# A change to a kernel

A Trainium2 kernel in raw Bass. Each change is traced through the code before it is run; then its result is given, and at the end why.

## The inputs

The reference program's inputs, by name, type and shape:

~~~text
L0_attn_hidden_states: float32 [2, 512, 256]
L0_attn_Wq: float32 [256, 2048]
L0_attn_Wk: float32 [256, 2048]
L0_attn_Wv: float32 [256, 2048]
L0_attn_Wo: float32 [2048, 256]
L0_attn_bo: float32 [256]
L0_ffn_router_w: float32 [256, 8]
L0_ffn_gate_w: float32 [8, 256, 256]
L0_ffn_up_w: float32 [8, 256, 256]
L0_ffn_down_w: float32 [8, 256, 256]
L0_ffn_shared_gate_w: float32 [256, 256]
L0_ffn_shared_up_w: float32 [256, 256]
L0_ffn_shared_down_w: float32 [256, 256]
L1_attn_Wqkv: float32 [256, 384]
L1_attn_bqkv: float32 [384]
L1_attn_Wo: float32 [256, 256]
L1_attn_bo: float32 [256]
L1_ffn_router_w: float32 [256, 8]
L1_ffn_gate_w: float32 [8, 256, 256]
L1_ffn_up_w: float32 [8, 256, 256]
L1_ffn_down_w: float32 [8, 256, 256]
L1_ffn_shared_gate_w: float32 [256, 256]
L1_ffn_shared_up_w: float32 [256, 256]
L1_ffn_shared_down_w: float32 [256, 256]
~~~

## The kernel

This version passes the check below. Parts that the changes do not touch are left out, as marked.

~~~python
from contextlib import ExitStack
import concourse.bass as bass
from concourse import mybir
F32 = mybir.dt.float32
F32R = mybir.dt.float32r
BF16 = mybir.dt.bfloat16
I32 = mybir.dt.int32
U32 = mybir.dt.uint32
ALU = mybir.AluOpType
ACT = mybir.ActivationFunctionType
AX = mybir.AxisListType
P = 128
B, S, D = 2, 512, 256
NT = B * S // P
TB = S // P
KC = D // P
EPS = 1e-5
INNER = 2048
SL = 512
NS = INNER // SL
CH = SL // P
HC = 64
E, F = 8, 256
FC = F // P
NR = NT + E - 1
NSF = 4
NU = NT + NR
def routed(u):
    return u - NSF if NSF <= u < NSF + NR else None
def shared_tile(u):
    return u if u < NSF else u - NR
NQ, NKV, HD = 32, 8, 8
GH = NQ // NKV
QKV = HD * (NQ + 2 * NKV)
KEND = HD * (NQ + NKV)
HW = 64
MAXAT = 6 * HD
VW = 32
NG = B * NKV
SCALE = float(1.0 / HD ** 0.5)
def build(nc, a, out, phases=4):
    ctx = ExitStack()
    with ctx:
        def sem(name):
            return ctx.enter_context(nc.semaphore(name))
        arena_at = [0]
        names = {}
        def at(name, shape, dt, where):
            n = 1
            for d in shape[1:]:
                n *= d
            size = n * (2 if dt == BF16 else 4)
            t = nc.alloc_sbuf_tensor_at(name, shape, dt, offset=where[0])
            where[0] += (size + 31) // 32 * 32
            assert where[0] <= LIMIT, (name, where[0], LIMIT, here[0])
            return t
        base = nc.sbuf_base
        LIMIT = nc.sbuf_usable_end
        fence = ctx.enter_context(nc.sbuf_tensor("arena", [P, (LIMIT - base - 256) // 4], F32))
        here = [(base + 31) // 32 * 32]
        x = at("x", [P, NT, D], F32, here)
        in_xn = [here[0]]
        xn = at("xn", [P, NT, D], F32, here)
        in_xT = [here[0]]
        xT = at("xT", [P, KC, B * S], F32, here)
        in_y, l1_in_y = [here[0]], [here[0]]
        y = at("y", [P, NT, D], F32, here)
        ident = at("ident", [P, P], F32, here)
        identb = at("identb", [P, P], BF16, here)
        ones = at("ones", [P, P], F32, here)
        onesb = at("onesb", [P, P], BF16, here)
        below = at("below", [P, P], BF16, here)
        same_head = at("same_head", [P, P], F32, here)
        pick_r = at("pick_r", [P, CH, P], F32R, here)
        up_to = at("up_to", [P, E, E], F32, here)
        rows_at = at("rows_at", [P, NT], F32, here)
        tile_no = at("tile_no", [P, 16], F32, here)
        rank_key = at("rank_key", [P, E], F32, here)
        mhalf = at("mhalf", [P, NT], F32, here)
        stat = at("stat", [P, NT, 6], F32, here)
        mv = at("mv", [P, NT, 2], F32, here)
        var = [at(f"var{i}", [P, NT], F32, here) for i in range(2)]
        nmean = [at(f"nmean{i}", [P, NT], F32, here) for i in range(2)]
        rstd = [at(f"rstd{i}", [P, NT], F32, here) for i in range(2)]
        shift = [at(f"shift{i}", [P, NT], F32, here) for i in range(2)]
        bo0 = at("bo0", [P, D], F32, here)
        bo1 = at("bo1", [P, D], F32, here)
        zeros = at("zeros", [P, D], F32, here)
        router = [at(f"router{l}", [P, KC, 32], F32, here) for l in range(2)]
        shared_gu = at("shared_gu", [P, KC, 2 * F], F32, here)
        shared_d = at("shared_d", [P, FC, D], F32, here)
        l0 = [here[0]]
        xT_hi = at("xT_hi", [P, KC, B * S], F32R, in_xT)
        xT_lo = at("xT_lo", [P, KC, B * S], F32R, in_y)
# ... lines 95 to 106 left out
        kv = [at(f"kv{b}", [P, CH, P], F32, l0) for b in range(B)]
        pick = at("pick", [P, CH, P], F32, in_kv)
        kvo_hi = [at(f"kvo_hi{b}", [P, CH, D], F32R, l0) for b in range(B)]
        kvo_lo = [at(f"kvo_lo{b}", [P, CH, D], F32R, l0) for b in range(B)]
        ksum = at("ksum", [P, SL], F32, in_xn)
        ksum_t = at("ksum_t", [P, 2, SL], F32, l0)
        nk = [at(f"nk{b}", [P, CH * 34], F32, l0) for b in range(B)]
        rec = at("rec", [P, P], F32, in_xn)
        rec_hi = [at(f"rec_hi{b}", [P, SL], F32R, w) for b, w in enumerate((in_xn, l0))]
        rec_lo = [at(f"rec_lo{b}", [P, SL], F32R, w) for b, w in enumerate((in_xn, l0))]
        me = [here[0]]
        w_gu = at("w_gu", [P, E, KC, 2 * F], F32, me)
        in_wd = me[0]
        w_d = at("w_d", [P, E, FC, D], F32, me)
        y_shared = at("y_shared", [P, NT, D], F32, me)
        xg = [at(f"xg{i}", [P, D], F32, me) for i in range(4)]
        xgT = [at(f"xgT{i}", [P, KC, P], F32, me) for i in range(2)]
        sg = [at(f"sg{i}", [P, F], F32, me) for i in range(2)]
        h = [at(f"h{i}", [P, F], F32, me) for i in range(2)]
        hT = [at(f"hT{i}", [P, FC, P], F32, me) for i in range(2)]
        yr = [at(f"yr{i}", [P, D], F32, me) for i in range(4)]
        lgT = at("lgT", [P, 2 * P], F32, me)
# ... lines 129 to 141 left out
        slot = at("slot", [P, NT], U32, me)
# ... lines 143 to 160 left out
        bqkv = at("bqkv", [P, QKV], F32, l1)
        wqkv = at("wqkv", [P, KC, QKV], F32, l1)
        wo1 = at("wo1", [P, KC, D], F32, l1)
# ... lines 164 to 167 left out
        rest, ks = [rest0, rest1], [ks0, ks1]
        qT1 = [at(f"qT1_{i}", [P, 2, S], BF16, l1_in_y) for i in range(2)]
        qT2 = [at(f"qT2_{i}", [P, 2, S], BF16, l1_in_y) for i in range(2)]
        att = xn
        psum = ctx.enter_context(nc.psum_tensor("psum", [P, 8 * 512], F32))
        ps = [psum[:, i * 512:(i + 1) * 512] for i in range(8)]
        sorted_x = [nc.dram_tensor(f"sorted_x{l}", [NR * P, D], F32).ap() for l in range(2)]
        sorted_y = [nc.dram_tensor(f"sorted_y{l}", [NR * P, D], F32).ap() for l in range(2)]
        x_loaded = sem("x_loaded")
        small_loaded = sem("small_loaded")
        consts = sem("consts")
        const_casts = sem("const_casts")
        zeroed = sem("zeroed")
        var_ready, rstd_ready = ([sem(f"{n}_{of}") for of in "xy"] for n in ("var_ready", "rstd_ready"))
        dve_chain = sem("dve_chain")
        xn_ready, xT_made, xT_ready = sem("xn_ready"), sem("xT_made"), sem("xT_ready")
        x_summed = sem("x_summed")
        last_summed = sem("last_summed")
        stored = sem("stored")
        w_loaded = {n: sem(f"w_loaded_{n}") for n in ("k", "q", "v", "o")}
        w_hi_ready, w_lo_ready = ({n: sem(f"w_{p}_{n}") for n in "kq"} for p in ("hi", "lo"))
        split_hi, split_lo, xT_lo_ready = sem("split_hi"), sem("split_lo"), sem("xT_lo_ready")
        product = sem("product")
# ... lines 191 to 199 left out
        def trio(name):
            return [sem(f"{name}{l}") for l in range(2)]
        moe_w, shared_w = trio("moe_w"), trio("shared_w")
        lgT_ready, logits_made, hot_ready, rank_made = trio("lgT_ready"), trio("logits_made"), trio("hot_ready"), trio("rank_made")
        rank_read, logits_read = trio("rank_read"), trio("logits_read")
        slot_ready, expert_ready = trio("slot_ready"), trio("expert_ready")
        best_ready, score_ready, scaled = trio("best_ready"), trio("score_ready"), trio("scaled")
        scattered = trio("scattered")
        xg_loaded = [[sem(f"xg_loaded{l}_{i}") for i in range(4)] for l in range(2)]
        xgT_made, xgT_ready = trio("xgT_made"), trio("xgT_ready")
        gu_made, silu_ready, h_ready = trio("gu_made"), trio("silu_ready"), trio("h_ready")
        hT_made, hT_ready, d_made, yr_ready = trio("hT_made"), trio("hT_ready"), trio("d_made"), trio("yr_ready")
        yr_stored = [[sem(f"yr_stored{l}_{i}") for i in range(4)] for l in range(2)]
        gathered = [[sem(f"gathered{l}_{t}") for t in range(NT)] for l in range(2)]
        qkv_made, qkv_ready, turn_copied = (sem(n) for n in ("qkv_made", "qkv_ready", "turn_copied"))
        q_stacked, k_stacked = trio("q_stacked"), trio("k_stacked")
        ks0_consts, l1_consts, l1_loaded, part_ready = sem("ks0_consts"), sem("l1_consts"), sem("l1_loaded"), sem("part_ready")
        turned = sem("turned")
        s1_made, max_read, max_ready = sem("s1_made"), sem("max_read"), sem("max_ready")
        s2_made, exp_ready = sem("s2_made"), sem("exp_ready")
# ... lines 220 to 223 left out
        def split_mm(o, lhs, rhs, start, stop, **kw):
            nc.tensor.matmul(o, lhs[0], rhs[0], start=start, stop=False, **kw)
            nc.tensor.matmul(o, lhs[0], rhs[1], start=False, stop=False, **kw)
            return nc.tensor.matmul(o, lhs[1], rhs[0], start=False, stop=stop, **kw)
        HEAD = [("Q", 0, j) for j in range(2, CH)] + [("G", 0, c) for c in range(KC)] + [("S", 0, 0)]
        HEAD += [("KV", 0, 0)] + [("G", 1, c) for c in range(KC)] + [("N", 0, 0)]
        HEAD += [("Q", 1, 0), ("Q", 1, 1), ("S", 1, 0), ("Q", 1, 2), ("Q", 1, 3), ("KV", 1, 0), ("N", 1, 0)]
        TAIL = [("BC", 0, 0), ("KVO", 0, 0), ("K+", 0, 0), ("BC", 0, 1), ("KVO", 0, 1), ("K+", 0, 1), ("BC", 0, 2),
# ... lines 232 to 235 left out
        STREAM = [(0, ("K", b, t)) for b in range(B) for t in range(TB)] + [(0, ("Q", 0, j)) for j in range(2)]
# ... lines 237 to 240 left out
        PRODUCTS = [x_ for x_ in STREAM if x_[1][0] != "OUT"]
        BY_ACT = [x_ for x_ in PRODUCTS if x_[1][0] in ("K", "G", "Q", "KVO")]
        BY_DVE = [x_ for x_ in PRODUCTS if x_[1][0] in ("K", "S", "KV", "N", "KVO", "BC")]
        BANKS = 4
        def made(s, n):
            return PRODUCTS.index((s, n)) + 1
        def act_through(s, n):
            return BY_ACT.index((s, n)) + 1
        def dve_through(s, n):
            return BY_DVE.index((s, n)) + 1
        def bank(s, n):
            return ps[PRODUCTS.index((s, n)) % BANKS]
        acc = [[ps[4 + 2 * b + i] for i in range(2)] for b in range(B)]
        NORMS = 8
        def load(eng, dst, src, s):
            return eng.dma_start(dst, src).then_inc(s, 16)
        def sync_program(sp):
# ... lines 258 to 275 left out
                if s:
                    sp.wait_ge(product, made(s - 1, ("KVO", 1, 1)))
                load(sp, stage["o"][:], rows[:, s * CH:(s + 1) * CH, :], w_loaded["o"])
                if s == 1:
                    small_loads(sp)
            for p in range(1, phases):
                if p == 2:
                    load(sp, wqkv[:], a["L1_attn_Wqkv"].rearrange("(c p) n -> p c n", p=P), l1_loaded)
                    load(sp, bqkv[:], a["L1_attn_bqkv"].partition_broadcast(P), l1_loaded)
                    load(sp, wo1[:], a["L1_attn_Wo"].rearrange("(c p) n -> p c n", p=P), l1_loaded)
                else:
                    sp_moe(sp, p // 2)
            for t in range(NT):
                sp.wait_ge(x_summed, (phases - 1) * NT + t + 1)
                sp.dma_start(out.rearrange("b (t p) d -> p (b t) d", p=P)[:, t, :], x[:, t, :]).then_inc(stored, 16)
            sp.wait_ge(stored, 16 * NT)
        def small_loads(sp):
            for dst, name in ((bo0, "L0_attn_bo"), (bo1, "L1_attn_bo")):
                load(sp, dst[:], a[name].partition_broadcast(P), small_loaded)
            sp.wait_ge(consts, N_CONSTS)
            for l in range(2):
                load(sp, router[l][:, :, 0:E], a[f"L{l}_ffn_router_w"].rearrange("(c p) n -> p c n", p=P), small_loaded)
            for l in range(2):
                for i in range(NR):
                    load(sp, sorted_x[l][i * P:(i + 1) * P, :], zeros[:], zeroed)
        SMALL = 16 * 4
        def shared_loads(sp, l):
            pre = f"L{l}_ffn_"
            if l:
                sp.wait_ge(gu_made[0], NU)
                sp.wait_ge(d_made[0], NU)
            for i, n in enumerate(("gate", "up")):
                load(sp, shared_gu[:, :, i * F:(i + 1) * F], a[f"{pre}shared_{n}_w"].rearrange("(c p) f -> p c f", p=P),
                     shared_w[l])
            load(sp, shared_d[:], a[f"{pre}shared_down_w"].rearrange("(c p) f -> p c f", p=P), shared_w[l])
        def sp_moe(sp, l):
            pre = f"L{l}_ffn_"
            shared_loads(sp, l)
            sp.wait_ge(y_ready, (2 * l + 1) * NT)
            for e in range(E):
                for i, n in enumerate(("gate", "up")):
                    load(sp, w_gu[:, e, :, i * F:(i + 1) * F], a[f"{pre}{n}_w"][e].rearrange("(c p) f -> p c f", p=P),
                         moe_w[l])
                load(sp, w_d[:, e], a[f"{pre}down_w"][e].rearrange("(c p) f -> p c f", p=P), moe_w[l])
            sp.wait_ge(scattered[l], 16 * NT)
            def fetch(r):
                if r >= 4:
                    sp.wait_ge(xgT_made[l], r - 3)
                load(sp, xg[r % 4][:], sorted_x[l][r * P:(r + 1) * P, :], xg_loaded[l][r % 4])
            for r in range(NR + 5):
                if r < NR:
                    fetch(r)
                if r >= 5:
                    o = r - 5
                    sp.wait_ge(yr_ready[l], NSF + o + 1)
                    load(sp, sorted_y[l][o * P:(o + 1) * P, :], yr[o % 4][:], yr_stored[l][o % 4])
        N_CONSTS = 13
        def gpsimd_program(pool):
            g = nc.gpsimd
            count = [0]
            def link(ins):
                count[0] += 1
                ins.then_inc(pool_chain, 1)
                pool.wait_ge(pool_chain, count[0])
            def weight_lo(n, s):
                full, hi, lo = {"k": (wk_f, wk_hi, wk_lo), "q": (wq_f, wq_hi, wq_lo)}[n]
                if s:
                    pool.wait_ge(product, made(s - 1, (n.upper(), 1, TB - 1)))
                pool.wait_ge(w_hi_ready[n], s + 1)
                g.tensor_tensor(lo[:], full[:], hi[:].bitcast(F32), ALU.subtract).then_inc(w_lo_ready[n], 1)
            g.memset(zeros[:], 0.0).then_inc(consts, 1)
            g.memset(ones[:], 1.0).then_inc(consts, 1)
            g.memset(mhalf[:], -0.5).then_inc(consts, 1)
            link(g.memset(ident[:], 0.0))
            g.affine_select(out=ident[:], in_=ident[:], compare_op=ALU.not_equal, fill=1.0, base=0,
                            pattern=[[-1, P]], channel_multiplier=1).then_inc(consts, 1)
            for half in range(2):
                pool_rstd(pool, 0, 0, half)
            weight_lo("k", 0)
            weight_lo("q", 0)
            link(g.memset(below[:], 1.0))
            g.affine_select(out=below[:], in_=below[:], compare_op=ALU.is_gt, fill=0.0, base=0,
                            pattern=[[1, P]], channel_multiplier=-1).then_inc(consts, 1)
            link(g.memset(pick[:], 0.0))
            for t in range(TB):
                ins = g.affine_select(out=pick[:], in_=pick[:], compare_op=ALU.not_equal, fill=1.0, base=-32 * t,
                                      pattern=[[-2, CH], [-1, 2], [0, P // 2]], channel_multiplier=1)
                if t < TB - 1:
                    link(ins)
            ins.then_inc(consts, 1)
            link(g.memset(up_to[:], 1.0))
            g.affine_select(out=up_to[:], in_=up_to[:], compare_op=ALU.is_ge, fill=0.0, base=0,
                            pattern=[[1, E], [-1, E]], channel_multiplier=0).then_inc(consts, 1)
            kw = dict(channel_multiplier=0, allow_small_or_imprecise_dtypes=True)
            g.iota(rows_at[:], pattern=[[P, NT]], base=0, **kw).then_inc(consts, 1)
            g.iota(tile_no[:], pattern=[[1, 16]], base=0, **kw).then_inc(consts, 1)
            g.iota(rank_key[:], pattern=[[-1, E]], base=E, **kw).then_inc(consts, 1)
            g.memset(onesb[:], 1.0).then_inc(consts, 1)
            for l in range(2):
                g.memset(router[l][:], 0.0).then_inc(consts, 1)
            pool_l0(pool, link, weight_lo)
            for p in range(1, phases):
                norms = [(1, p - 1, 0), (1, p - 1, 1), (0, p, 0), (0, p, 1)]
                for of, block_, half in norms if p != 3 else [norms[i] for i in (0, 2, 1, 3)]:
                    pool_rstd(pool, of, block_, half)
                if p == 2:
                    pool_l1_loop(pool, link)
                if p != 2:
                    pool_moe(pool, p // 2)
            for half in range(2):
                pool_rstd(pool, 1, phases - 1, half)
        def pool_rstd(pool, of, p, half):
            sl = slice(half * TB, (half + 1) * TB)
            n = 2 * p + half
            pool.wait_ge(consts, 3)
            pool.wait_ge(var_ready[of], 2 * (n + 1))
            nc.gpsimd.tensor_tensor(rstd[of][:, sl], var[of][:, sl], mhalf[:, sl], ALU.pow).then_inc(rstd_ready[of], 1)
            pool.wait_ge(rstd_ready[of], 2 * n + 1)
            nc.gpsimd.tensor_tensor(shift[of][:, sl], nmean[of][:, sl], rstd[of][:, sl],
                                    ALU.mult).then_inc(rstd_ready[of], 1)
        def pool_l1(pool):
            g = nc.gpsimd
            g.memset(vals[:], 0.0).then_inc(l1_consts, 1)
            g.memset(ks[1][:].bitcast(F32), 0.0).then_inc(l1_consts, 1)
            for b in range(B):
                g.memset(qs[b][:, :, :, MAXAT:HW].bitcast(F32), 0.0).then_inc(l1_consts, 1)
            pool.wait_ge(l1_consts, 4)
            for ver in range(2):
                at_ = ver * HW + MAXAT
                g.memset(ks[1][:, :, :, ver, at_:at_ + 3], 1.0).then_inc(l1_consts, 1)
            g.memset(vals[:, :, :, HD:HD + 1], 1.0).then_inc(l1_consts, 1)
        def pool_l0(pool, link, weight_lo):
            g = nc.gpsimd
            for half in range(2):
                sl = slice(half * TB, (half + 1) * TB)
                pool.wait_ge(split_hi, half + 1)
                g.tensor_tensor(xn_lo[:, sl], xn[:, sl], xn_hi[:, sl].bitcast(F32), ALU.subtract).then_inc(split_lo, 1)
            pool.wait_ge(split_lo, 2)
            for b in range(B):
                for zero in (nk[b], rec_hi[b], rec_lo[b]):
                    g.memset(zero[:].bitcast(F32), 0.0).then_inc(rec_zeroed, 1)
            for s in range(NS):
                for b in range(B):
                    pool.wait_ge(dve_done, dve_through(s, ("K", b, TB - 1)))
                    hi, lo = k_hi[b][:].bitcast(F32), k_lo[b][:].bitcast(F32)
                    if s or b:
                        pool.wait_ge(product, made(s, ("S", 0, 0)) if b else made(s - 1, ("S", 1, 0)))
                    link(g.tensor_tensor(ksum_t[:], hi[:, 0:2], hi[:, 2:4], ALU.add))
                    link(g.tensor_tensor(rest_of(lo)[0], lo[:, 0], lo[:, 1], ALU.add))
# ... lines 425 to 429 left out
                    weight_lo("k", s + 1)
                    weight_lo("q", s + 1)
        def rest_of(_):
            return [ksum[:]]
        def pool_moe(pool, l):
            g = nc.gpsimd
            pool.wait_ge(zeroed, 16 * 2 * NR)
            pool.wait_ge(slot_ready[l], 1)
            for t in range(NT):
                pool.wait_ge(scaled[l], t + 1)
                g.indirect_dma_start(sorted_x[l][:, :], bass.IndirectOffsetOnAxis(ap=slot[:, t:t + 1], axis=0),
                                     xn[:, t, :], None).then_inc(scattered[l], 16)
            if l == 0 and phases > 2:
                pool_l1(pool)
            for i in range(4):
                n = len([r for r in range(NR) if r % 4 == i])
                pool.wait_ge(yr_stored[l][i], 16 * n)
            for t in range(NT):
                g.indirect_dma_start(y[:, t, :], None, sorted_y[l][:, :],
                                     bass.IndirectOffsetOnAxis(ap=slot[:, t:t + 1], axis=0)).then_inc(gathered[l][t], 16)
        def vector_program(dve):
            v = nc.vector
            count = [0]
            def link(ins):
                count[0] += 1
                ins.then_inc(dve_chain, 1)
                dve.wait_ge(dve_chain, count[0])
            def mark(ins):
                count[0] += 1
                ins.then_inc(dve_chain, 1)
            def settle():
                dve.wait_ge(dve_chain, count[0])
            dve.wait_ge(consts, 4)
            v.tensor_copy(identb[:], ident[:]).then_inc(const_casts, 1)
            for i in range(2):
                for j in range(2):
                    v.memset(same_head[i * HC:(i + 1) * HC, j * HC:(j + 1) * HC], float(i == j)).then_inc(const_casts, 1)
            def stats(src, half, make=None, y_before=0):
                of = int(src is y)
                tiles = range(half * TB, (half + 1) * TB)
# ... lines 470 to 479 left out
                sl = slice(half * TB, (half + 1) * TB)
                v.tensor_scalar(var[of][:, sl], mv[:, sl, 1], EPS, None, ALU.add).then_inc(var_ready[of], 1)
                v.tensor_scalar(nmean[of][:, sl], mv[:, sl, 0], -1.0, None, ALU.mult).then_inc(var_ready[of], 1)
            def close_y(p, half, make_y):
                stats(y, half, make_y, p * NT)
# ... lines 485 to 498 left out
            def residual(p, make_y):
                if p == 2:
                    close_y(p, 1, make_y)
                    close_x(p, 1)
                else:
                    for half in range(2):
                        close_y(p, half, make_y)
                    for half in range(2):
                        close_x(p, half)
            def turn_lo(i):
                dve.wait_ge(xT_ready, i + 1)
                cols = slice(i * 256, (i + 1) * 256)
                v.tensor_tensor(xT_lo[:, :, cols], ps[4 + i][:].rearrange("p (c n) -> p c n", c=KC),
                                xT_hi[:, :, cols].bitcast(F32), ALU.subtract).then_inc(xT_lo_ready, 1)
# ... lines 513 to 523 left out
            def l0_y(t):
                dve.wait_ge(out_done, t // TB + 1)
                v.tensor_tensor(y[:, t, :], acc[t // TB][t % TB // 2][:, t % 2 * D:(t % 2 + 1) * D], bo0[:],
                                ALU.add).then_inc(y_ready, 1)
# ... lines 528 to 533 left out
            def q_low(s, b, j):
                dve.wait_ge(q_hi_ready, (s * B + b) * CH + j + 1)
                v.tensor_tensor(q_lo[b][:, j], q[b][:, j], q_hi[b][:, j].bitcast(F32), ALU.subtract).then_inc(q_lo_ready, 1)
# ... lines 537 to 583 left out
        def dve_moe(dve, link, l):
# ... lines 585 to 613 left out
            link(v.tensor_reduce(slot_f[:], place[:], AX.X, ALU.add))
            v.tensor_copy(slot[:], slot_f[:]).then_inc(slot_ready[l], 1)
            dve.wait_ge(score_ready[l], 1)
            for t in range(NT):
                v.tensor_scalar(xn[:, t, :], xn[:, t, :], score[:, t:t + 1], None, ALU.mult).then_inc(scaled[l], 1)
            link(v.tensor_tensor(past[:], tile_no[:].unsqueeze(2).to_broadcast([P, 16, E]),
                                 tiles_end[:].unsqueeze(1).to_broadcast([P, 16, E]), ALU.is_ge))
# ... lines 621 to 623 left out
            for i in range(NU + 2):
# ... lines 625 to 629 left out
                if i >= 2:
# ... lines 631 to 633 left out
                    if r is not None and r >= 4:
                        dve.wait_ge(yr_stored[l][r % 4], 16 * (r // 4))
                    dst = y_shared[:, shared_tile(u), :] if r is None else yr[r % 4][:]
                    v.tensor_copy(dst, ps[6 + u % 2][:, 0:D]).then_inc(yr_ready[l], 1)
            dve.wait_ge(yr_ready[l], NU)
            def moe_y(t):
                dve.wait_ge(gathered[l][t], 16)
                v.tensor_tensor(y[:, t, :], y[:, t, :], y_shared[:, t, :], ALU.add).then_inc(y_ready, 1)
            return moe_y
        def scalar_program(act):
            def turn(p, i):
                act.wait_ge(xT_made, 4 * p + i + 1)
                cols = slice(i * 256, (i + 1) * 256)
                dst = xT_hi if p == 0 else xT
                nc.scalar.activation(dst[:, :, cols], ps[i if p else 4 + i][:].rearrange("p (c n) -> p c n", c=KC),
                                     ACT.Copy).then_inc(xT_ready, 1)
            def weight_hi(n, s):
                full, hi = {"k": (wk_f, wk_hi), "q": (wq_f, wq_hi)}[n]
                if s:
                    act.wait_ge(product, made(s - 1, (n.upper(), 1, TB - 1)))
                    act.wait_ge(w_lo_ready[n], s)
                act.wait_ge(w_loaded[n], 16 * (s + 1))
                nc.scalar.activation(hi[:], full[:], ACT.Copy).then_inc(w_hi_ready[n], 1)
            def normalise(p):
                for half in range(2):
                    if p == 0 and half == 1:
                        weight_hi("k", 0)
                    act.wait_ge(rstd_ready[0], 2 * (2 * p + half + 1))
                    for t in range(half * TB, (half + 1) * TB):
                        nc.scalar.activation(xn[:, t, :], x[:, t, :], ACT.Identity, bias=shift[0][:, t:t + 1],
                                             scale=rstd[0][:, t:t + 1]).then_inc(xn_ready, 1)
                    turn(p, 2 * half)
                    turn(p, 2 * half + 1)
            def complete(p):
                for t in range(NT):
                    if p == phases - 1:
                        act.wait_ge(last_summed, t + 1)
                        act.wait_ge(rstd_ready[1], 2 * (2 * p + t // TB + 1))
                    nc.scalar.activation(x[:, t, :], x[:, t, :], ACT.Identity,
                                         bias=shift[1][:, t:t + 1]).then_inc(x_summed, 1)
            normalise(0)
            weight_hi("q", 0)
            for s, n in PRODUCTS:
                kind, b, i = n
                pt = bank(s, n)
                if (s, n) in BY_ACT:
# ... lines 680 to 686 left out
                    elif kind == "Q":
                        if s:
                            act.wait_ge(q_lo_ready, ((s - 1) * B + b) * CH + i + 1)
                        nc.scalar.activation(q[b][:, i], pt[:], ACT.Relu).then_inc(act_done, 1)
                    else:
# ... lines 692 to 700 left out
            for p in range(1, phases):
# ... lines 702 to 704 left out
                    act_l1(act)
                else:
                    act_moe(act, p // 2)
                if p == 1 and phases > 2:
                    act.wait_ge(gu_made[0], NU)
                    nc.scalar.activation(ks0[:].bitcast(F32).rearrange("p t g v n -> p (t g v n)").rearrange(
                        "p (r d) -> p r d", d=D), zeros[:].unsqueeze(1).to_broadcast([P, TB * NKV * P // D, D]),
                        ACT.Copy).then_inc(ks0_consts, 1)
                    act.wait_ge(ks0_consts, 1)
                    for ver in range(2):
                        at_ = ver * HW + MAXAT
                        nc.scalar.activation(ks0[:, :, :, ver, at_:at_ + 3], ones[:, 0:TB * NKV * 3].rearrange(
                            "p (t g i) -> p t g i", t=TB, g=NKV), ACT.Copy).then_inc(ks0_consts, 1)
            complete(phases - 1)
        def act_moe(act, l):
            act.wait_ge(best_ready[l], 1)
            nc.scalar.activation(score[:], best[:], ACT.Sigmoid).then_inc(score_ready[l], 1)
            for i in range(-2, NU + 1):
# ... lines 723 to 735 left out
                if 0 <= r < NR:
                    act.wait_ge(xgT_made[l], r + 1)
                    if r >= 2:
                        act.wait_ge(gu_made[l], i + 1)
                    nc.scalar.activation(xgT[r % 2][:], ps[r % 2][:, 0:D].rearrange("p (c n) -> p c n", c=KC),
                                         ACT.Copy).then_inc(xgT_ready[l], 1)
        def tensor_program(pe):
            mm = nc.tensor.matmul
            def turn_x(p):
                if p == 0:
                    pe.wait_ge(consts, 4)
                for i in range(4):
                    for t in (2 * i, 2 * i + 1):
                        pe.wait_ge(xn_ready, NT * p + t + 1)
                        for c in range(KC):
                            last = nc.tensor.transpose(ps[i if p else 4 + i][:, c * 256 + t % 2 * P:c * 256 + (t % 2 + 1) * P],
                                                       xn[:, t, c * P:(c + 1) * P], ident[:])
                    last.then_inc(xT_made, 1)
# ... lines 754 to 761 left out
        def pe_l0(pe):
            mm = nc.tensor.matmul
            def out_mm(s, b, t, j):
                o = acc[b][t // 2][:, t % 2 * D:(t % 2 + 1) * D]
                tok = slice(t * P, (t + 1) * P)
                return split_mm(o, (q_hi[b][:, j, tok], q_lo[b][:, j, tok]), (kvo_hi[b][:, j], kvo_lo[b][:, j]),
                                start=(s == 0 and j == 0 and t % 2 == 0), stop=(s == NS - 1 and j == CH - 1),
                                skip_group_check=True)
            for s, n in STREAM:
                kind, b, i = n
                if kind == "OUT":
                    if i % 2 == 0:
                        pe.wait_ge(dve_done, dve_through(s, ("KVO", b, i // 2)))
                    pe.wait_ge(q_lo_ready, (s * B + b) * CH + i + 1)
                    for t in range(TB):
                        last = out_mm(s, b, t, i)
# ... lines 778 to 823 left out
                elif kind == "N":
                    pe.wait_ge(dve_done, dve_through(s, ("S", b, 0)))
                    pe.wait_ge(act_done, act_through(s, ("Q", b, CH - 1)))
                    for j in range(CH):
                        for t in range(TB):
# ... lines 829 to 841 left out
        def pe_moe(pe, l):
# ... lines 843 to 856 left out
            def ranks():
                pe.wait_ge(hot_ready[l], 1)
                for t in range(NT):
                    o = ps[7][:, t * E:(t + 1) * E]
                    for j in range(t):
                        mm(o, onesb[:], hot[:, j], start=(j == 0), stop=False)
                    mm(o, below[:], hot[:, t], start=(t == 0), stop=True)
                for j in range(NT):
                    last = mm(ps[7][:, NT * E:(NT + 1) * E], onesb[:], hot[:, j], start=(j == 0), stop=(j == NT - 1))
                last.then_inc(rank_made[l], 1)
# ... lines 867 to 885 left out
            def turn_h(u):
                pe.wait_ge(h_ready[l], u + 1)
                if u >= 2:
                    pe.wait_ge(hT_ready[l], u - 1)
                for c in range(FC):
                    last = nc.tensor.transpose(ps[4 + u % 2][:, c * P:(c + 1) * P], h[u % 2][:, c * P:(c + 1) * P], ident[:])
                last.then_inc(hT_made[l], 1)
            def turn_rows(r):
                pe.wait_ge(xg_loaded[l][r % 4], 16 * (r // 4 + 1))
                if r >= 2:
                    pe.wait_ge(xgT_ready[l], r - 1)
                for c in range(KC):
                    last = nc.tensor.transpose(ps[r % 2][:, c * P:(c + 1) * P], xg[r % 4][:, c * P:(c + 1) * P], ident[:])
                last.then_inc(xgT_made[l], 1)
            def down(u):
                r = routed(u)
                pe.wait_ge(hT_ready[l], u + 1)
                if u == 0:
                    pe.wait_ge(logits_read[l], 1)
                elif u == 1:
                    pe.wait_ge(rank_read[l], 1)
                else:
                    pe.wait_ge(yr_ready[l], u - 1)
                for c in range(FC):
                    w = shared_d[:, c] if r is None else w_d[:, bass.ds(experts[r], 1), c, :]
                    last = mm(ps[6 + u % 2][:, 0:D], hT[u % 2][:, c], w, start=(c == 0), stop=(c == FC - 1))
                last.then_inc(d_made[l], 1)
# ... lines 913 to 929 left out
        STEPS = NG * TB
        LAG = 7
        PROJ_AT = STEPS + 1
        PROJ_BANK = [ps[2 + t % 2] for t in range(TB)] + ps[TB:NT]
        QKV_BANK = (4, 5, 6, 0, 1, 2, 3, 4)
# ... lines 935 to 948 left out
        END = STEPS + 12
        FIRST = [("k", 0, t) for t in range(TB)] + [("q1", 0, 0)]
        TURNS = FIRST + [x_ for c_ in range(END) for x_ in turns_at(c_)]
        BY_READER = {"act": [x_ for x_ in TURNS if x_[0] != "o"], "dve": [x_ for x_ in TURNS if x_[0] == "o"]}
        def turn_no(what):
            return TURNS.index(what) + 1
        def turn_bank(n):
            return ps[(7, 5, 6, 7, 5)[n] if n < len(FIRST) else 7]
        LAST_IN_BANK = {3: 0, 4: 1, 5: 3}
        def wait_read(eng, what):
            if what[0] == "o":
                eng.wait_ge(att_ready, BY_READER["dve"].index(what) + 1)
            else:
                eng.wait_ge(turn_copied, BY_READER["act"].index(what) + 1)
        def act_l1(act):
            def copy_turn(what):
                kind, b, i = what
                act.wait_ge(turned, turn_no(what))
                turned_ = turn_bank(TURNS.index(what)).bitcast(BF16)
                if kind == "k":
                    half, t = i // TB, i % TB
                    dst, src = kT[b][:, half * 4:half * 4 + 4, :, t * P:(t + 1) * P], turned_.rearrange(
                        "p (g w n) -> p g w n", g=4, w=2)
                else:
                    dst, src = (qT1 if kind == "q1" else qT2)[i % 2][:], turned_.rearrange("p (i n) -> p i n", i=2)
                nc.scalar.activation(dst, src, ACT.Copy).then_inc(turn_copied, 1)
            def query_stack(hh, i):
                act.wait_ge(part_ready, 3 * hh + i + 1)
                for t in range(TB):
                    stack_queries(nc.scalar, 0, t, i, HALVES[hh]).then_inc(q_stacked[0], 1)
# ... lines 979 to 1002 left out
        HALVES = (slice(0, NQ // 2), slice(NQ // 2, NQ))
        QUERY_AT = ((0, 3), (3, 2), (5, 1))
        def stack_queries(eng, b, t, i, heads=slice(0, NQ)):
            at_, n = QUERY_AT[i]
            nh = heads.stop - heads.start
            dst = qs[b][:, t, heads, at_ * HD:(at_ + n) * HD].rearrange("p h (n d) -> p h n d", d=HD)
            src = part[b][i][:, t, heads.start * HD:heads.stop * HD].rearrange(
                "p (h d) -> p h d", d=HD).unsqueeze(2).to_broadcast([P, nh, n, HD])
            if eng is nc.scalar:
                return eng.activation(dst, src, ACT.Copy)
            return eng.tensor_copy(dst, src)
        def stack_keys(eng, b, ver, at_, i):
            return eng.tensor_copy(ks[b][:, :, :, ver, ver * HW + at_ * HD:ver * HW + (at_ + 1) * HD],
                                   part[b][i][:, :, NQ * HD:].rearrange("p t (g d) -> p t g d", d=HD))
        KEY_PARTS = (0, 1, 2, 0, 1, 0)
# ... lines 1018 to 1020 left out
            def split(k, tiles, cols):
                i = k // 2
                src = qkv[:, b * TB + tiles.start:b * TB + tiles.stop, cols] if i == 0 else rest[b][i - 1][:, tiles, cols]
                if k % 2 == 0:
                    link(g.tensor_copy(part[b][i][:, tiles, cols], src))
                else:
                    link(g.tensor_tensor(rest[b][i][:, tiles, cols], src, part[b][i][:, tiles, cols], ALU.subtract))
# ... lines 1028 to 1100 left out
            def scores2(d, i):
                n, kc = d // TB, d % TB
                b, g = n // NKV, n % NKV
                if kc == 0 and i == 0:
                    wait_read(pe, ("q2", 0, n))
                for ver in range(2):
                    k = d * GH + 2 * i + ver
                    if k >= 2:
                        pe.wait_ge(exp_ready, k - 1)
                    mm(ps[4 + ver], kT[b][:, g, ver, kc * P:(kc + 1) * P], qT2[n % 2][:, i, :], start=True,
                       stop=True).then_inc(s2_made, 1)
            def weigh(d):
                n, kc = d // TB, d % TB
                b, g = n // NKV, n % NKV
                pe.wait_ge(exp_ready, (d + 1) * GH)
                if kc == 0 and n:
                    pe.wait_ge(oT_ready, n)
                for j in range(GH):
                    last = mm(ps[6][j * VW:(j + 1) * VW, :], vals[:, b * TB + kc, g, :], pr[d % 3][:, j],
                              start=(kc == 0), stop=(kc == TB - 1), skip_group_check=True)
                last.then_inc(av_done, 1)
# ... lines 1122 to 1134 left out
            def project(t):
                if t < TB:
                    pe.wait_ge(att0_copied, t + 1)
                    if t >= 2:
                        pe.wait_ge(y_ready, 2 * NT + t - 1)
                else:
                    pe.wait_ge(att1_copied, t - TB + 1)
                for c in range(KC):
                    last = mm(PROJ_BANK[t][:, 0:D], xT[:, c, t * P:(t + 1) * P], wo1[:, c],
                              start=(c == 0), stop=(c == KC - 1))
                last.then_inc(proj_made, 1)
# ... lines 1146 to 1175 left out
            def take(t):
                dve.wait_ge(qkv_made, t + 1)
                v.tensor_tensor(qkv[:, t, :], ps[QKV_BANK[t]][:, 0:QKV], bqkv[:], ALU.add).then_inc(qkv_ready, 1)
# ... lines 1179 to 1193 left out
            def query_step(hh, k):
                i, cols = k // 2, slice(HALVES[hh].start * HD, HALVES[hh].stop * HD)
                src = qkv[:, 0:TB, cols] if i == 0 else rest[0][i - 1][:, :, cols]
                if k % 2 == 0:
                    v.tensor_copy(part[0][i][:, :, cols], src).then_inc(part_ready, 1)
                    dve.wait_ge(part_ready, 3 * hh + i + 1)
                else:
                    link(v.tensor_tensor(rest[0][i][:, :, cols], src, part[0][i][:, :, cols], ALU.subtract))
# ... lines 1202 to 1208 left out
            def maximum(c, i):
                n, t = c // TB, c % TB
                dve.wait_ge(s1_made, 2 * c + i + 1)
                if t == 0 and n >= 2:
                    dve.wait_ge(max_ready, n - 1)
                v.tensor_reduce(mx[n % 2][:, t, 2 * i:2 * i + 2], psum[:, i * 1024:(i + 1) * 1024].rearrange(
                    "p (h n) -> p h n", h=2), AX.X, ALU.max, negate=True).then_inc(max_read, 1)
# ... lines 1216 to 1228 left out
            def l1_y(t):
                dve.wait_ge(proj_made, t + 1)
                v.tensor_tensor(y[:, t, :], PROJ_BANK[t][:, 0:D], bo1[:], ALU.add).then_inc(y_ready, 1)
            def copy_att(t):
                dve.wait_ge(attT_made, t + 1)
                v.tensor_copy(xT[:, :, t * P:(t + 1) * P],
                              ps[t % 2][:, 0:D].rearrange("p (c n) -> p c n", c=KC)).then_inc(att0_copied, 1)
# ... lines 1236 to 1257 left out
        def _(eng):
            sync_program(eng)
        @block.gpsimd
        def _(eng):
            gpsimd_program(eng)
        @block.vector
        def _(eng):
            vector_program(eng)
        @block.scalar
        def _(eng):
            scalar_program(eng)
        @block.tensor
        def _(eng):
            tensor_program(eng)
_INS = ['L0_attn_hidden_states', 'L0_attn_Wq', 'L0_attn_Wk', 'L0_attn_Wv', 'L0_attn_Wo', 'L0_attn_bo',
# ... lines 1273 to 1276 left out
def kernel(**inputs):
# ... lines 1278 to 1282 left out
    for name in _INS:
        arr = np.ascontiguousarray(inputs[name])
        arrays[f"in_{name}"] = arr
        args[name] = nc.dram_tensor(f"in_{name}", arr.shape, mybir.dt.from_np(arr.dtype), kind="ExternalInput").ap()
    out = nc.dram_tensor("out_x", (B, S, D), F32, kind="ExternalOutput").ap()
# ... lines 1288 to 1291 left out
~~~

## The check

Each version is built for the chip and then run in the instruction-level simulator with its race detector on. The run must end, and the outputs must be finite and agree with the reference within bounds. A version can fail by a data race, a semaphore race, a deadlock, NaN or inf, wrong values, a read of memory that it has not written, or a refusal by the build. The simulator fills memory that was never written with NaN and refuses most reads of bytes that still belong to an earlier tile.

## Change 1, to the kernel above

~~~diff
--- before.py
+++ after.py
@@ -23,7 +23,8 @@
 E, F = 8, 256
 FC = F // P
 NR = NT + E - 1
-NSF = 4
+NSF = 6
+NXG = 8
 NU = NT + NR
 def routed(u):
     return u - NSF if NSF <= u < NSF + NR else None
@@ -60,7 +61,8 @@
         here = [(base + 31) // 32 * 32]
         x = at("x", [P, NT, D], F32, here)
         in_xn = [here[0]]
-        xn = at("xn", [P, NT, D], F32, here)
+        xn_id = at("xn_id", [P, NT, D + 1], F32, here)
+        xn = xn_id[:, :, 0:D]
         in_xT = [here[0]]
         xT = at("xT", [P, KC, B * S], F32, here)
         in_y, l1_in_y = [here[0]], [here[0]]
@@ -85,7 +87,7 @@
         shift = [at(f"shift{i}", [P, NT], F32, here) for i in range(2)]
         bo0 = at("bo0", [P, D], F32, here)
         bo1 = at("bo1", [P, D], F32, here)
-        zeros = at("zeros", [P, D], F32, here)
+        zeros = at("zeros", [P, D + 1], F32, here)
         router = [at(f"router{l}", [P, KC, 32], F32, here) for l in range(2)]
         shared_gu = at("shared_gu", [P, KC, 2 * F], F32, here)
         shared_d = at("shared_d", [P, FC, D], F32, here)
@@ -110,7 +112,7 @@
         kvo_lo = [at(f"kvo_lo{b}", [P, CH, D], F32R, l0) for b in range(B)]
         ksum = at("ksum", [P, SL], F32, in_xn)
         ksum_t = at("ksum_t", [P, 2, SL], F32, l0)
-        nk = [at(f"nk{b}", [P, CH * 34], F32, l0) for b in range(B)]
+        nk = [at(f"nk{b}", [P, CH * 34], F32, in_xn) for b in range(B)]
         rec = at("rec", [P, P], F32, in_xn)
         rec_hi = [at(f"rec_hi{b}", [P, SL], F32R, w) for b, w in enumerate((in_xn, l0))]
         rec_lo = [at(f"rec_lo{b}", [P, SL], F32R, w) for b, w in enumerate((in_xn, l0))]
@@ -119,7 +121,7 @@
         in_wd = me[0]
         w_d = at("w_d", [P, E, FC, D], F32, me)
         y_shared = at("y_shared", [P, NT, D], F32, me)
-        xg = [at(f"xg{i}", [P, D], F32, me) for i in range(4)]
+        xg = [at(f"xg{i}", [P, D + 1], F32, me) for i in range(NXG)]
         xgT = [at(f"xgT{i}", [P, KC, P], F32, me) for i in range(2)]
         sg = [at(f"sg{i}", [P, F], F32, me) for i in range(2)]
         h = [at(f"h{i}", [P, F], F32, me) for i in range(2)]
@@ -171,8 +173,8 @@
         att = xn
         psum = ctx.enter_context(nc.psum_tensor("psum", [P, 8 * 512], F32))
         ps = [psum[:, i * 512:(i + 1) * 512] for i in range(8)]
-        sorted_x = [nc.dram_tensor(f"sorted_x{l}", [NR * P, D], F32).ap() for l in range(2)]
-        sorted_y = [nc.dram_tensor(f"sorted_y{l}", [NR * P, D], F32).ap() for l in range(2)]
+        sorted_x = [nc.dram_tensor(f"sorted_x{l}", [NR * P, D + 1], F32).ap() for l in range(2)]
+        routed_y = [nc.dram_tensor(f"routed_y{l}", [1 + B * S, D], F32).ap() for l in range(2)]
         x_loaded = sem("x_loaded")
         small_loaded = sem("small_loaded")
         consts = sem("consts")
@@ -181,6 +183,7 @@
         var_ready, rstd_ready = ([sem(f"{n}_{of}") for of in "xy"] for n in ("var_ready", "rstd_ready"))
         dve_chain = sem("dve_chain")
         xn_ready, xT_made, xT_ready = sem("xn_ready"), sem("xT_made"), sem("xT_ready")
+        numbered = sem("numbered")
         x_summed = sem("x_summed")
         last_summed = sem("last_summed")
         stored = sem("stored")
@@ -205,12 +208,12 @@
         slot_ready, expert_ready = trio("slot_ready"), trio("expert_ready")
         best_ready, score_ready, scaled = trio("best_ready"), trio("score_ready"), trio("scaled")
         scattered = trio("scattered")
-        xg_loaded = [[sem(f"xg_loaded{l}_{i}") for i in range(4)] for l in range(2)]
+        xg_loaded = [[sem(f"xg_loaded{l}_{i}") for i in range(NXG)] for l in range(2)]
         xgT_made, xgT_ready = trio("xgT_made"), trio("xgT_ready")
         gu_made, silu_ready, h_ready = trio("gu_made"), trio("silu_ready"), trio("h_ready")
         hT_made, hT_ready, d_made, yr_ready = trio("hT_made"), trio("hT_ready"), trio("d_made"), trio("yr_ready")
         yr_stored = [[sem(f"yr_stored{l}_{i}") for i in range(4)] for l in range(2)]
-        gathered = [[sem(f"gathered{l}_{t}") for t in range(NT)] for l in range(2)]
+        gathered = [[sem(f"gathered{l}_{t}") for t in range(0, NT, 2)] for l in range(2)]
         qkv_made, qkv_ready, turn_copied = (sem(n) for n in ("qkv_made", "qkv_ready", "turn_copied"))
         q_stacked, k_stacked = trio("q_stacked"), trio("k_stacked")
         ks0_consts, l1_consts, l1_loaded, part_ready = sem("ks0_consts"), sem("l1_consts"), sem("l1_loaded"), sem("part_ready")
@@ -279,11 +282,7 @@
                 if s == 1:
                     small_loads(sp)
             for p in range(1, phases):
-                if p == 2:
-                    load(sp, wqkv[:], a["L1_attn_Wqkv"].rearrange("(c p) n -> p c n", p=P), l1_loaded)
-                    load(sp, bqkv[:], a["L1_attn_bqkv"].partition_broadcast(P), l1_loaded)
-                    load(sp, wo1[:], a["L1_attn_Wo"].rearrange("(c p) n -> p c n", p=P), l1_loaded)
-                else:
+                if p != 2:
                     sp_moe(sp, p // 2)
             for t in range(NT):
                 sp.wait_ge(x_summed, (phases - 1) * NT + t + 1)
@@ -319,16 +318,20 @@
                 load(sp, w_d[:, e], a[f"{pre}down_w"][e].rearrange("(c p) f -> p c f", p=P), moe_w[l])
             sp.wait_ge(scattered[l], 16 * NT)
             def fetch(r):
-                if r >= 4:
-                    sp.wait_ge(xgT_made[l], r - 3)
-                load(sp, xg[r % 4][:], sorted_x[l][r * P:(r + 1) * P, :], xg_loaded[l][r % 4])
-            for r in range(NR + 5):
-                if r < NR:
-                    fetch(r)
-                if r >= 5:
-                    o = r - 5
-                    sp.wait_ge(yr_ready[l], NSF + o + 1)
-                    load(sp, sorted_y[l][o * P:(o + 1) * P, :], yr[o % 4][:], yr_stored[l][o % 4])
+                if r >= NXG:
+                    sp.wait_ge(yr_stored[l][(r - NXG) % 4], 16 * ((r - NXG) // 4 + 1))
+                load(sp, xg[r % NXG][:], sorted_x[l][r * P:(r + 1) * P, :], xg_loaded[l][r % NXG])
+            for r in range(NR):
+                fetch(r)
+            if l == 0 and phases > 2:
+                load(sp, wqkv[:], a["L1_attn_Wqkv"].rearrange("(c p) n -> p c n", p=P), l1_loaded)
+                load(sp, bqkv[:], a["L1_attn_bqkv"].partition_broadcast(P), l1_loaded)
+                load(sp, wo1[:], a["L1_attn_Wo"].rearrange("(c p) n -> p c n", p=P), l1_loaded)
+            for i in range(4):
+                sp.wait_ge(yr_stored[l][i], 16 * len([r for r in range(NR) if r % 4 == i]))
+            rows = routed_y[l][1:, :].rearrange("(t p) d -> p t d", p=P)
+            for t in range(0, NT, 2):
+                load(sp, y[:, t:t + 2, :], rows[:, t:t + 2, :], gathered[l][t // 2])
         N_CONSTS = 13
         def gpsimd_program(pool):
             g = nc.gpsimd
@@ -433,20 +436,21 @@
             return [ksum[:]]
         def pool_moe(pool, l):
             g = nc.gpsimd
+            g.iota(xn_id[:, :, D:D + 1].bitcast(U32), pattern=[[P, NT], [0, 1]], base=1,
+                   channel_multiplier=1).then_inc(numbered, 1)
+            pool.wait_ge(numbered, l + 1)
             pool.wait_ge(zeroed, 16 * 2 * NR)
             pool.wait_ge(slot_ready[l], 1)
             for t in range(NT):
                 pool.wait_ge(scaled[l], t + 1)
                 g.indirect_dma_start(sorted_x[l][:, :], bass.IndirectOffsetOnAxis(ap=slot[:, t:t + 1], axis=0),
-                                     xn[:, t, :], None).then_inc(scattered[l], 16)
+                                     xn_id[:, t, :], None).then_inc(scattered[l], 16)
             if l == 0 and phases > 2:
                 pool_l1(pool)
-            for i in range(4):
-                n = len([r for r in range(NR) if r % 4 == i])
-                pool.wait_ge(yr_stored[l][i], 16 * n)
-            for t in range(NT):
-                g.indirect_dma_start(y[:, t, :], None, sorted_y[l][:, :],
-                                     bass.IndirectOffsetOnAxis(ap=slot[:, t:t + 1], axis=0)).then_inc(gathered[l][t], 16)
+            for r in range(NR):
+                pool.wait_ge(yr_ready[l], NSF + r + 1)
+                g.indirect_dma_start(routed_y[l][:, :], bass.IndirectOffsetOnAxis(
+                    ap=xg[r % NXG][:, D:D + 1].bitcast(U32), axis=0), yr[r % 4][:], None).then_inc(yr_stored[l][r % 4], 16)
         def vector_program(dve):
             v = nc.vector
             count = [0]
@@ -637,7 +641,8 @@
                     v.tensor_copy(dst, ps[6 + u % 2][:, 0:D]).then_inc(yr_ready[l], 1)
             dve.wait_ge(yr_ready[l], NU)
             def moe_y(t):
-                dve.wait_ge(gathered[l][t], 16)
+                if t % 2 == 0:
+                    dve.wait_ge(gathered[l][t // 2], 16)
                 v.tensor_tensor(y[:, t, :], y[:, t, :], y_shared[:, t, :], ALU.add).then_inc(y_ready, 1)
             return moe_y
         def scalar_program(act):
@@ -708,7 +713,7 @@
                 if p == 1 and phases > 2:
                     act.wait_ge(gu_made[0], NU)
                     nc.scalar.activation(ks0[:].bitcast(F32).rearrange("p t g v n -> p (t g v n)").rearrange(
-                        "p (r d) -> p r d", d=D), zeros[:].unsqueeze(1).to_broadcast([P, TB * NKV * P // D, D]),
+                        "p (r d) -> p r d", d=D), zeros[:, 0:D].unsqueeze(1).to_broadcast([P, TB * NKV * P // D, D]),
                         ACT.Copy).then_inc(ks0_consts, 1)
                     act.wait_ge(ks0_consts, 1)
                     for ver in range(2):
@@ -891,11 +896,11 @@
                     last = nc.tensor.transpose(ps[4 + u % 2][:, c * P:(c + 1) * P], h[u % 2][:, c * P:(c + 1) * P], ident[:])
                 last.then_inc(hT_made[l], 1)
             def turn_rows(r):
-                pe.wait_ge(xg_loaded[l][r % 4], 16 * (r // 4 + 1))
+                pe.wait_ge(xg_loaded[l][r % NXG], 16 * (r // NXG + 1))
                 if r >= 2:
                     pe.wait_ge(xgT_ready[l], r - 1)
                 for c in range(KC):
-                    last = nc.tensor.transpose(ps[r % 2][:, c * P:(c + 1) * P], xg[r % 4][:, c * P:(c + 1) * P], ident[:])
+                    last = nc.tensor.transpose(ps[r % 2][:, c * P:(c + 1) * P], xg[r % NXG][:, c * P:(c + 1) * P], ident[:])
                 last.then_inc(xgT_made[l], 1)
             def down(u):
                 r = routed(u)
~~~

### Trace

1. The diff in order.
- `NSF` goes 4 to 6; `NXG = 8` is new; `NU` stays 23.
- `xn` becomes the first 256 columns of `xn_id` [128, 8, 257]; `zeros` gets 257 columns.
- `nk` moves from `l0` to `in_xn`.
- `xg` becomes eight buffers of 257 columns.
- `sorted_x` rows grow to 257; `sorted_y` becomes `routed_y` with 1025 rows.
- Semaphores: `numbered` is new, `xg_loaded` has eight entries, `gathered` has four.
- SP: the L1 weight loads move inside `sp_moe(0)`, `fetch` gets a new wait, the row stores leave, and four loads into `y` arrive.
- Pool: an iota is added, the scatter carries the extra column, and an indirect store per routed tile replaces the final gathers.
- DVE `moe_y`, the ACT `zeros` slice and PE `turn_rows` follow.

2. `NSF = 6`. `routed(u)` gives r = 0 at u = 6 and r = 14 at u = 20. `shared_tile` gives 0..5, then 21 - 15 = 6 and 22 - 15 = 7, so all eight tiles appear once. DVE increments `yr_ready` once per u, so routed tile r is count u + 1 = `NSF + r + 1`, which is Pool's wait: 7 for r = 0, 21 for r = 14. In ACT, `xgT` reuse waits `gu_made >= i + 1`; it is right if the unseen r is `i + 2 - NSF`. That definition is left out.

3. Bytes of `in_xn`. `xn_id` holds 8 * 257 * 4 = 8224 bytes. Printed tenants: ksum 0-2048, nk 2048-3136, rec 3136-3648, rec_hi[0] 3648-5696, rec_lo[0] 5696-7744. They fit; further tenants in lines 95 to 106 are not visible. The SBUF total cannot be formed. xg alone grows from 4096 to 8 * 1056 = 8448 bytes, while l0 loses 1088.

4. Does Pool's zeroing now hit xn tile 7 (bytes 7196-8224) before PE has transposed it? The old layout ended at 6656, inside tile 6. Pool first waits `split_lo` 2, hence `split_hi` 2. Tiles 6 and 7 share one `last.then_inc(xT_made, 1)`, so an ordering by that count for tile 6 also covers tile 7. The increment of `split_hi` is left out, but Pool's own read of xn is closed by `pool.wait_ge(split_lo, 2)`.

5. Does anything overwrite nk while N products need it? xn is next written in `normalise(1)`, after `rstd_ready[0]`, which follows the statistics of x after the L0 residual, thus after `out_done`. The N products precede that. Closed.

6. The iota writes `xn_id[:, :, D:D + 1]` as U32: 1 + p + 128t, from 1 to 1024. GpSimd may write SBUF, and the pattern has eight by one elements, as the output does. In layer 0 the preceding `pool_rstd` calls wait for statistics of the post-L0 x, so old tenants of those bytes are finished. ACT and DVE write columns 0:256 only. `pool.wait_ge(numbered, l + 1)` orders the iota before the scatter. In layer 1 the second iota follows Pool's `yr_ready[0]` waits, which descend from `scattered[0]`, so the old scatter has read its column.

7. Padding rows. `zeros` is memset whole, and `zeroed` counts 16 * 2 * 15, so every `sorted_x` row has id bits 0 until a token lands there. Tokens receive ids t*128 + p + 1. Columns 0:256 alone enter the transposes, so id bits never enter arithmetic.

8. xg reuse. For r = 8, SP waits `yr_stored[0] >= 16`, meaning store 0 has read its index from xg[0]. For r = 14 it waits `yr_stored[2] >= 32`, store 6. PE's transpose of r - 8 is upstream of that store through `yr_ready`. PE waits `xg_loaded[r % 8]` at 16 for r = 0..7 and 32 for r = 8..14. Each load on one semaphore is separated by a whole pass, so no two are in flight.

9. yr reuse and counts. DVE before r = 4 waits `yr_stored[0] >= 16`, now incremented by Pool's store. Store 4 cannot issue before that copy, so one semaphore never has two stores in flight. This meets the Trainium skill's DMA page, which warns about concurrent DMAs sharing a semaphore. Final waits: residues 0, 1, 2 have four stores, 64; residue 3 has three, 48.

10. Can the engines lock? Pool needs yr, which needs xg r; SP holds fetch r only for store r - 8, and Pool issues that without needing later fetches. `pool_l1` waits only its own `l1_consts`. SP no longer owes a store. No cycle.

11. The stores into `routed_y`. Index xg[:, 256] was loaded before PE's `turn_rows`, and `yr_ready` carries that order to Pool. All 128 indices lie in 0..1024 and the tensor has 1025 rows. Token rows are unique. Padding rows all name row 0, both within one DMA and across neighbouring ones: stores 0 and 1 have no mutual wait. The skill's DMA page says indices must be unique within one DMA, else one writer's data lands, and that a shared queue does not order a later DMA's write after an earlier DMA's write. Thus row 0 has an unordered write after write. Its contents come from zero rows, and `routed_y[l][1:, :]` never reads it. The values are safe. A detector tracking touched DRAM rows could flag it; the passing code's unordered scatters use unique slots, so they do not settle that. This remains open.

12. Loading y. Row 1 + t*128 + p lands in `y[p, t]`, and every token row was written. SP's `yr_stored` waits descend from DVE's `yr_ready`, after DVE's earlier use of y. `gathered[t // 2]` reaches 16 once; DVE waits at even t, and the odd tile follows in queue order. Is there a missing wait for odd t? The even wait covers both columns of the same DMA. Closed.

13. Early L1 loads. They follow fetch 14, so routed tiles may still run. Whether wqkv, bqkv and wo1 overlap live MoE buffers depends on the omitted start of `l1`; nothing printed shows an overlap. `l1_loaded` still receives three loads.

14. Remaining hunks: `zeros[:, 0:D]` keeps the ACT broadcast shape; `xn` as a view keeps [128, 8, 256] for scaling, transpose and `att`.

15. Weighing. No certain fault appears in the printed lines. The riskiest new access is the indirect store by xg ids: `yr_ready` closes its operands, and `routed_y[l][1:, :]` keeps its shared row out of the result. The unordered row 0 writes are the leading possible failure, as a data race, with the unseen L1 placement second. The forecast is a pass with moderate confidence.

Verdict before the run: it passes the check (chance of passing: 63 in 100).

### Result

The version failed with a data race.

~~~text
RaceCondition: Single-core race (core 0)
WRITE(routed_y0) without proper synchronization with prior op WRITE(routed_y0) that updates yr_stored0_0 to 16, but this WRITE only waited on yr_stored0_0 >= 0. Both are SDMA packets (numbered per (queue, engine) ring, over the whole run, in the order their producers registered them): prior is packets on SWDGE queue 0 (qPoolDynamic) engines 8,9,10,11,12,13,14,15 (#8 on engine 0); current is packets on SWDGE queue 0 (qPoolDynamic) engines 4,5,6,7,8,9,10,11,12,13,14,15 (#10 on engine 0): the two DMAs spray these bytes over their engines differently (or the simulator does not know which engine mo [cut]
Prior Instruction I-662 :  PL DMACopy out=[dt.float32@routed_y0_set:[[256, 1025], [1, 256]]] in=[dt.float32@yr0_140_set:[[256, 128], [1, 256]], dt.uint32@xg0_124_set+256:[[257, 128], [1, 1]], R[Pool_last_index_660]] queue=qPoolDynamic mode=Copy oob_is_err=True cce_op=AluOpType.bypass single_packet=False ant_dge_precooked=False  update:S[yr_stored0_0]+=16
Current Instruction I-670 :  PL DMACopy out=[dt.float32@routed_y0_set:[[256, 1025], [1, 256]]] in=[dt.float32@yr2_142_set:[[256, 128], [1, 256]], dt.uint32@xg2_126_set+256:[[257, 128], [1, 1]], R[Pool_last_index_668]] queue=qPoolDynamic mode=Copy oob_is_err=True cce_op=AluOpType.bypass single_packet=False ant_dge_precooked=False  update:S[yr_stored0_2]+=16
~~~

## Trying a fix

Step 11 found it: I-662 (store 0) and I-670 (store 2) both write row 0 of `routed_y0`, and I-670 waited only for `yr_stored0_0 >= 0`. The engine sentence is cut. Pool must wait for each preceding store; the shared loop covers both layers.

~~~diff
--- before.py
+++ after.py
@@ -450,4 +450,6 @@
             for r in range(NR):
                 pool.wait_ge(yr_ready[l], NSF + r + 1)
+                if r:
+                    pool.wait_ge(yr_stored[l][(r - 1) % 4], 16 * ((r - 1) // 4 + 1))
                 g.indirect_dma_start(routed_y[l][:, :], bass.IndirectOffsetOnAxis(
                     ap=xg[r % NXG][:, D:D + 1].bitcast(U32), axis=0), yr[r % 4][:], None).then_inc(yr_stored[l][r % 4], 16)
~~~

Before store r, Pool now waits for the full count of store r - 1, so by induction all earlier row 0 writes have landed. The awaited store never depends on a later one, so no cycle arises. Repeated row 0 indices inside one store remain, but that row is never read, and I-662 got past the detector with them. The main risk is the earlier L1 loads, whose placement is left out. A pass is more likely than not. Chance of passing: 73 in 100.

The patched version passed the check.

The pass confirms that ordering the stores removes the race; the early L1 loads also pass. The patched version was not run on a chip. It removes the race, but what is read back from `routed_y` is the same without the wait, and it adds order that tiles without padding do not need, giving up the overlap of up to four stores. Padding ids and dump rows of its own for each tile would remove the row that the stores share. "I-662 got past the detector with them" is inferred: the message shows no indices. The pass supports it: 896 padding rows in 15 tiles put more than one in some tile, so some store repeats row 0 and the check accepts it. That row 0 is the shared row is inferred too, since the message names only the tensor: token ids are unique, and row 0 is the only row that two stores can share.

## Why change 1 failed

The rule is the message's: the later write must wait for the earlier one's completion. The Trainium skill's DMA page agrees that a shared queue does not order a later DMA's write after an earlier DMA's write. Before the change, each `sorted_y` store had its own rows.

On a chip the result is not harmed by this: `routed_y[l][1:, :]` never reads row 0, and the copy does not accumulate. Only the checker objects (chip not run).

The trace in hindsight. Step 11 reached the place: "row 0 has an unordered write after write". It then weighed harmless values against a check that counts a data race as failure, and left "This remains open". Step 15 turned that into a pass, with "No certain fault appears in the printed lines".

The printed text already decided it: the check runs with "its race detector on", and its verdict does not ask whether a row is read. What step 11 omitted was the count. 15 * 128 slots less 1024 tokens leave 896 padding rows, in at least seven tiles. Step 9's `yr_stored` wait orders only stores at least four apart, and at most four of 15 tiles can lie pairwise that far apart. So some unordered pair both write row 0 whatever the routing.

Step 11 named stores 0 and 1; the message names 0 and 2. Why 1 is absent is not shown.

The second suspicion, the early L1 loads, is not borne out: the patched version still has them in that place.

To carry over. When two DMAs can write the same bytes, as when several indirect stores send padding to one dump row, check that the later one is ordered after the earlier one's full completion count. A row that nothing reads still counts as a write-write race in this check.
